# A change to a kernel

A Trainium2 kernel in raw Bass. Each change is traced through the code before it is run; then its result is given, and at the end why.

## The inputs

The reference program's inputs, by name, type and shape:

~~~text
x: float32 [2500, 256]
src: int32 [40000]
dst: int32 [40000]
edge_weight: float32 [40000]
L0_gnn_W0: float32 [256, 256]
L0_gnn_al0: float32 [8, 32]
L0_gnn_ar0: float32 [8, 32]
L0_gnn_b0: float32 [256]
L0_gnn_W1: float32 [256, 256]
L0_gnn_al1: float32 [8, 32]
L0_gnn_ar1: float32 [8, 32]
L0_gnn_b1: float32 [256]
L2_gnn_wn0: float32 [256, 512]
L2_gnn_wr0: float32 [256, 512]
L2_gnn_b0: float32 [512]
L2_gnn_wn1: float32 [512, 256]
L2_gnn_wr1: float32 [512, 256]
L2_gnn_b1: float32 [256]
L2_gnn_wn2: float32 [256, 128]
L2_gnn_wr2: float32 [256, 128]
L2_gnn_b2: float32 [128]
L2_gnn_dw0: float32 [128, 256]
L2_gnn_db0: float32 [256]
L2_gnn_dw1: float32 [256, 512]
L2_gnn_db1: float32 [512]
L2_gnn_dw2: float32 [512, 256]
L2_gnn_db2: float32 [256]
L3_gnn_W: float32 [4, 256, 64]
L3_gnn_a: float32 [4, 1, 128]
~~~

## The kernel

This version passes the check below. Parts that the changes do not touch are left out, as marked.

~~~python
import concourse.bass as bass
from concourse import mybir
from contextlib import ExitStack
P = 128
N = 2500
E = 40000
D = 256
NT = (N + P - 1) // P
NP = NT * P
LAST = N - (NT - 1) * P
NCH = (E + P - 1) // P
NG = (NCH + P - 1) // P
CENTRE = NP // 2
FAR = 1.0e6
BIG = float(2 ** 60)
# ... lines 16 to 22 stand in the diff
    def __init__(self, eng, sem):
        self.eng, self.sem, self.base, self.n = eng, sem, 0, 0
    def __call__(self, ins):
        ins.then_inc(self.sem, 1)
        self.n += 1
        return ins
    def wait(self):
        self.eng.wait_ge(self.sem, self.base + self.n)
    def begin(self, i, per):
        self.start, self.per = self.base + self.n, per
        self.base, self.n = self.start + i * per, 0
    def end(self, trips):
        assert self.n == self.per, (self.n, self.per)
        self.base, self.n = self.start + trips * self.per, 0
def build(nc, x, src, dst, ew, gat0, gat1, sage, dec, gat3, out):
    f32, f16, bf16, i32 = mybir.dt.float32, mybir.dt.float16, mybir.dt.bfloat16, mybir.dt.int32
    ALU, ACT, AX = mybir.AluOpType, mybir.ActivationFunctionType, mybir.AxisListType
    ds = bass.ds
    top = ExitStack()
    with top:
        def sb(name, shape, dt, ctx=top):
            return ctx.enter_context(nc.sbuf_tensor(name, shape, dt))
        names = [0]
        used = []
        class Phase(ExitStack):
            def sb(self, name, shape, dt):
                names[0] += 1
                return self.enter_context(nc.sbuf_tensor(f"{name}_{names[0]}", shape, dt))
# ... lines 51 to 53 left out
            def sem(self, name):
                names[0] += 1
                handle = nc.alloc_semaphore(f"{name}_{names[0]}")
                self.callback(lambda: used.append(handle))
                return handle
# ... lines 59 to 65 left out
        C = sb("C", [P, NT * NP], f16)
        HB = sb("HB", [P, NT * 264], f32)
        R = sb("R", [P, NT * 528], f32)
        Rh = R[:, :].bitcast(f16)
        ident = sb("ident", [P, P], f32)
        ident16 = sb("ident16", [P, P], f16)
# ... lines 72 to 74 left out
        XB = R[:, 0:NT * D]
# ... lines 76 to 78 left out
        wd = nc.dram_tensor("wd", [D * D, 1], f32, kind="Internal").ap()
        xd = nc.dram_tensor("xd", [P, NT * D], f32, kind="Internal").ap()
        rowd = nc.dram_tensor("rowd", [8, NP], f32, kind="Internal").ap()
# ... lines 82 to 92 left out
        def hold(eng, sem, value):
            eng.wait_ge(sem, value)
            eng.sem_inc(dum, 1)
        def chunk(value, most):
            return nc.s_assert_within(value, 0, most, skip_runtime_bounds_check_because=
                                      "a range of chunks starts below NCH and is at most NCH or four chunks long")
        def rows_in(eng, dest, dram, sem):
            eng.dma_start(dest[:, 0:(NT - 1) * D].rearrange("p (t f) -> p t f", f=D),
                          dram[0:(NT - 1) * P, :].rearrange("(t p) f -> p t f", p=P)).then_inc(sem, 16)
            eng.dma_start(dest[0:LAST, (NT - 1) * D:NT * D], dram[(NT - 1) * P:N, :]).then_inc(sem, 16)
        with Phase() as ph:
            raw = [ph.sb(f"raw{i}", [P, NG * P], dt) for i, dt in enumerate((i32, i32, f32))]
# ... lines 105 to 119 left out
            s_xz, s_set, s_in, s_rf, s_t, s_ev, s_lohi, s_all, s_iota, s_z, s_st, s_v = (
                ph.sem(n) for n in ("xz", "set", "in", "rf", "t", "ev", "lohi", "all", "iota", "z", "st", "v"))
# ... lines 122 to 148 left out
            def _(sp):
                sp.wait_ge(s_set, 4)
                full = NCH - 1 - (NG - 1) * P
                for q, a in enumerate((src, dst, ew)):
# ... lines 153 to 157 left out
                    sp.dma_start(raw[q][full:full + 1, (NG - 1) * P:(NG - 1) * P + E - (NCH - 1) * P],
                                 a[(NCH - 1) * P:E].rearrange("(c j) -> c j", c=1)).then_inc(s_in, 16)
                sp.dma_start(wd.rearrange("(p c) a -> p (c a)", p=P), zero[:, :]).then_inc(s_st, 16)
# ... lines 161 to 175 left out
            def _(v):
                ch = Chain(v, s_v)
# ... lines 178 to 240 left out
                ch(v.tensor_tensor(fours, lh[:, 1, :], first, ALU.subtract))
# ... lines 242 to 258 left out
                ch(v.tensor_tensor(table[:, 2 * NT:3 * NT], acc, row[:, 4, :], ALU.subtract))
# ... lines 260 to 264 left out
                ch(v.tensor_tensor(row[:, 5, 2:3], whi, wlo, ALU.subtract))
# ... lines 266 to 271 left out
        with Phase() as ph:
            node16 = ph.sb("node16", [P, NP], f16)
            ohs = ph.sb("ohs", [P, 4, NP], f16)
            ohd = ph.sb("ohd", [P, 4, P], f16)
# ... lines 276 to 280 left out
            s_c, s_oh, s_used, s_out, s_same, s_late, s_abs, s_kdone = (
                ph.sem(n) for n in ("c", "oh", "used", "out", "same", "late", "abs", "kd"))
            s_key = [ph.sem(f"key{w}") for w in range(2)]
            s_x = ph.sem("x")
# ... lines 285 to 288 left out
            bank = lambda b, side: acc[:, b + NB * (side == 1 and b in OWN), :]
            DR = (NCH + 4 * NT - 1) // (4 * NT)
            @block.gpsimd
            def _(g):
                g.iota(node16[:, :], pattern=[[1, NP]], base=-CENTRE, channel_multiplier=0,
# ... lines 294 to 299 left out
                with g.Fori(0, NT * DR // 2) as j:
                    for w in range(2):
# ... lines 302 to 304 left out
                        g.tensor_tensor(same[:, w, :, :], keyr[:, w, :, :],
                                        keyT[:, ds(i * 4, 4)].unsqueeze(2).to_broadcast([P, 4, P]),
                                        ALU.subtract).then_inc(s_same, 1)
# ... lines 308 to 321 left out
            def _(a):
                a.sem_inc(s_late, 8)
                a.sem_inc(s_kdone, 2)
                with a.Fori(0, NT // 2) as half:
                    for side in range(2):
                        t = half * 2 + side
                        fours = a.value_load(table[0:1, ds(t + NT, 1)], min_val=2, max_val=NCH)
                        before = a.value_load(table[0:1, ds(t + 2 * NT, 1)], min_val=0, max_val=NT * NCH)
                        for r in range(DR):
# ... lines 331 to 336 left out
                            for u in range(4):
                                a.activation(same[:, r % 2, u, :], junk[:, u, :], ACT.Relu, bias=1.0, scale=-1.0,
                                             accum_out=late[:, ds(n * 4 + u, 1)]).then_inc(s_late, 1)
                        hold(a, s_used, (before + fours) * 4 + 4)
                        for b in SHARED + OWN:
                            dest = C[:, :].rearrange("p (s d) -> p s d", d=NP)[:, b * PERBANK:(b + 1) * PERBANK, ds(t * P, P)]
                            a.activation(dest, bank(b, side).rearrange("p (s d) -> p s d", d=P), ACT.Copy).then_inc(s_out, 1)
# ... lines 344 to 359 left out
            def _(pe):
                pe.sem_inc(s_used, 4)
                pe.sem_inc(s_out, NB + 1)
                with pe.Fori(0, NT // 2) as half:
                    for side in range(2):
                        t = half * 2 + side
                        fours = pe.value_load(table[0:1, ds(t + NT, 1)], min_val=2, max_val=NCH)
                        before = pe.value_load(table[0:1, ds(t + 2 * NT, 1)], min_val=0, max_val=NT * NCH)
                        def four(i, opening):
                            for u in range(4):
                                pe.wait_ge(s_oh, (before + i) * 8 + u * 2 + 2)
                                for s in range(NT):
                                    b, q = divmod(s, PERBANK)
                                    first_ = opening and u == 0 and q == 0
                                    if first_ and b in [OWN[0]] + SHARED:
                                        pe.wait_ge(s_out, t * NB + 1 + (b in SHARED and 1 + SHARED.index(b)))
                                    m = pe.matmul(bank(b, side)[:, q * P:(q + 1) * P], ohs[:, u, s * P:(s + 1) * P],
                                                  ohd[:, u, :], start=first_, stop=True, skip_group_check=True)
# ... lines 378 to 381 left out
        with Phase() as ph:
            s_w = ph.sem("w")
# ... lines 384 to 388 left out
        X2 = R[:, NT * D:2 * NT * D]
        def skewed(eng, first, step, last):
            first(0, 0)
            with eng.Fori(0, (NT - 2) // 6) as i:
# ... lines 393 to 398 left out
        def norm_memory(ph):
            return {**{n: ph.sb(n, [P, w * NT], f32) for n, w in (("st", 6), ("mv", 2), ("sd", 1), ("nmr", 1))},
                    **{n: ph.sem(n) for n in ("s_add", "s_bn", "s_mv", "s_sd", "s_rs")}}
# ... lines 402 to 428 left out
        def attention(gat, nh, dh, split, norm, sgn, AB, scatter):
            K = D // P
            W2 = D + 2 * nh
            ABv = AB[:, 0:NT * 2 * nh].rearrange("p (t c) -> p t c", c=2 * nh)
            with Phase() as ph:
# ... lines 434 to 438 left out
                rT = ph.sb("rT", [nh, NP], f32)
# ... lines 440 to 442 left out
                psR = [ph.ps(f"psR{u}", [nh, P]) for u in range(2)]
                s_w, s_wx, s_xn, s_T, s_xT, s_M, s_out, s_v, s_rd = (
                    ph.sem(n) for n in ("w", "wx", "xn", "T", "xT", "M", "out", "v", "rd"))
                block = ph.enter_context(nc.Block())
                @block.sync
                def _(sp):
                    if split:
                        for h in range(nh):
# ... lines 451 to 461 left out
                    sp.dma_start(rowd[0:nh, :], rT[:, :]).then_inc(s_rd, 16)
                    sp.wait_ge(s_rd, 16)
                @block.vector
                def _(v):
                    ch = Chain(v, s_v)
                    v.wait_ge(s_w, 16 * (3 * nh if split else 3))
# ... lines 468 to 471 left out
                    for k in range(K):
                        for j in range(2):
                            last = v.tensor_reduce(Wx[:, k, D + j * nh:D + (j + 1) * nh],
# ... lines 475 to 481 left out
                    def turned(t, u):
                        hold(v, s_T, t + 3)
                        hold(v, s_M, t + 1)
                        v.tensor_copy(xT[:, u, :], psT[u][:, :]).then_inc(s_xT, 1)
                    def result(t, u):
                        hold(v, s_M, t + 3)
                        v.tensor_copy(AB[:, ds(t * 2 * nh, 2 * nh)], psH[u][:, D:W2]).then_inc(s_out, 1)
# ... lines 489 to 492 left out
                    def step(t, before, u):
                        turned(t, u)
                        result(before, 1 - u)
                    skewed(v, turned, step, result)
                @block.scalar
                def _(a):
                    if norm:
                        norm_scalar(a, m_)
                    with a.Fori(0, NT // 2) as i:
                        for u in range(2):
                            t = i * 2 + u
                            hold(a, s_T, t + 1)
                            if norm:
                                a.activation(xn[:, u, :], XB[:, ds(t * D, D)], ACT.Relu, bias=m_["nmr"][:, ds(t, 1)],
                                             scale=m_["sd"][:, ds(t, 1)]).then_inc(s_xn, 1)
                            else:
                                a.activation(xn[:, u, :], HB[:, ds(t * D, D)], ACT.Copy).then_inc(s_xn, 1)
                @block.tensor
                def _(pe):
                    pe.sem_inc(s_T, 2)
                    pe.sem_inc(s_M, 2)
# ... lines 514 to 518 left out
                            m = pe.transpose(psT[u][:, k * P:(k + 1) * P], xn[:, u, k * P:(k + 1) * P], ident[:, :])
                        m.then_inc(s_T, 1)
                    def product(t, u):
                        hold(pe, s_xT, t + 3)
                        hold(pe, s_out, t * 4 + 4)
                        for k in range(K):
                            pe.matmul(psH[u][:, :], xT[:, u, k * P:(k + 1) * P], Wx[:, k, :], start=k == 0, stop=k == K - 1)
                        for k in range(K):
                            m = pe.matmul(psR[u][:, :], Wx[:, k, D + nh:W2], xT[:, u, k * P:(k + 1) * P],
                                          start=k == 0, stop=k == K - 1)
                        m.then_inc(s_M, 1)
                    def step(t, before, u):
                        turn(t, u)
                        product(before, 1 - u)
                    skewed(pe, turn, step, product)
            cw = dh + 1
            S2 = nh * 2 * cw
            UV = Rh[:, 0:NT * 2 * S2].rearrange("p (t l c) -> p t l c", l=2, c=S2)
            VP = HB[:, :].bitcast(f16)[:, 0:NT * S2].rearrange("p (t l c) -> p t l c", l=2, c=S2 // 2)
            TH = NT * nh
            heads = Phase()
            with heads as hp:
# ... lines 541 to 546 stand in the diff
                    tt2 = ph.sb("tt2", [P, TH], f32)
                    top1, most = ph.sb("top1", [P, nh + 1], f32), ph.sb("most", [P, nh + 1], f32)
                    kap = ph.sb("kap", [P, 1], f32)
                    F = ph.sb("F", [P, 2, S2], f32)
                    s_vp, s_v, s_top, s_all, s_e, s_ex, s_fac, s_F, s_FV, s_hi, s_lo = (
                        ph.sem(n) for n in ("vp", "v", "top", "all", "e", "ex", "fac", "F", "FV", "hi", "lo"))
                    block = ph.enter_context(nc.Block())
                    th = lambda q: q[:, :].rearrange("p (t h) -> p t h", h=nh)
                    cv, rv = ABv[:, :, 0:nh], ABv[:, :, nh:2 * nh]
                    def side(eng, t, u, w, q, s_done):
                        Fv = F[:, u, :].rearrange("p (h w c) -> p h w c", w=2, c=cw)
                        Ht = HB[:, ds(t * D, D)].rearrange("p (h d) -> p h d", d=dh)
                        qt = q[:, ds(t * nh, nh)].unsqueeze(2)
                        hold(eng, s_lo, t + 1)
                        eng.tensor_tensor(Fv[:, :, w, 0:dh], Ht, qt.to_broadcast([P, nh, dh]), ALU.mult).then_inc(s_done, 1)
                        eng.tensor_copy(Fv[:, :, w, dh:cw], qt).then_inc(s_done, 1)
                    @block.gpsimd
                    def _(g):
                        g.wait_ge(s_top, 1)
                        g.partition_all_reduce(most[:, :], top1[:, :], P, bass.bass_isa.ReduceOp.max).then_inc(s_all, 1)
                        g.wait_ge(s_fac, 1)
                        with g.Fori(0, NT // 2) as i:
                            for u in range(2):
                                side(g, i * 2 + u, u, 1, V, s_FV)
                    @block.vector
                    def _(v):
                        ch = Chain(v, s_v)
                        ch(v.tensor_scalar(th(XC), cv, float(sgn), None, ALU.mult))
                        ch(v.tensor_scalar(th(cB), cv, BIG, None, ALU.mult))
                        if not split:
                            ch(v.tensor_scalar(th(cN), cv, -BIG, None, ALU.mult))
                        ch(v.tensor_reduce(top1[:, nh:nh + 1], hmax[:, :], AX.X, ALU.max))
                        ch.wait()
                        ch(v.tensor_scalar(XC[:, TH - nh:TH], XC[:, TH - nh:TH], padneg[:, 0:1], None, ALU.add))
                        ch.wait()
                        ch(v.tensor_reduce(top1[:, 0:nh], XC[:, :].rearrange("p (t h) -> p h t", h=nh), AX.X, ALU.max))
                        ch.wait()
                        v.sem_inc(s_top, 1)
                        v.wait_ge(s_all, 1)
                        A = most[:, 0:nh].unsqueeze(1).to_broadcast([P, NT, nh])
                        ch(v.tensor_tensor(th(XC), th(XC), A, ALU.subtract))
                        ch(v.tensor_tensor(th(tt), rv, A, ALU.add if sgn > 0 else ALU.subtract))
                        ch(v.tensor_scalar(kap[:, :], most[:, nh:nh + 1], 1.0, None, ALU.max))
                        ch.wait()
                        if sgn > 0:
                            ch(v.tensor_scalar(tt2[:, :], tt[:, :], -(1 - SLOPE), 0.0, ALU.mult, ALU.min))
                            ch.wait()
                            ch(v.tensor_scalar(tt[:, :], tt[:, :], 1 - SLOPE, 0.0, ALU.mult, ALU.min))
                        else:
                            ch(v.tensor_scalar(tt2[:, :], tt[:, :], 1 - SLOPE, 0.0, ALU.mult, ALU.max))
                            ch.wait()
                            ch(v.tensor_scalar(tt[:, :], tt[:, :], -(1 - SLOPE), 0.0, ALU.mult, ALU.max))
                            ch.wait()
                            ch(v.tensor_scalar(tt2[:, :], tt2[:, :], 80.0, None, ALU.min))
                            ch(v.tensor_scalar(tt[:, :], tt[:, :], 80.0, None, ALU.min))
                        ch(v.reciprocal(kap[:, :], kap[:, :]))
                        ch.wait()
                        v.tensor_scalar(kap[:, :], kap[:, :], TOP * LO, None, ALU.mult).then_inc(s_e, 1)
                        v.wait_ge(s_ex, 4)
# ... lines 606 to 611 stand in the diff
                            hold(v, s_hi, t + 1)
                            v.scalar_tensor_tensor(UV[:, ds(t, 1), 1, :], UV[:, ds(t, 1), 0, :], -LO,
                                                   F[:, u, :].unsqueeze(1), ALU.mult, ALU.add).then_inc(s_lo, 1)
                        def step(t, before, u):
                            side(v, t, u, 0, U, s_F)
                            low(before, 1 - u)
                        skewed(v, lambda t, u: side(v, t, u, 0, U, s_F), step, low)
                    @block.scalar
                    def _(a):
                        a.wait_ge(s_e, 1)
                        a.activation(U[:, :], XC[:, :], ACT.Exp).then_inc(s_ex, 1)
                        a.activation(V[:, :], XC[:, :], ACT.Exp, scale=SLOPE).then_inc(s_ex, 1)
                        a.activation(F1[:, :], tt[:, :], ACT.Exp).then_inc(s_ex, 1)
                        a.activation(F2[:, :], tt2[:, :], ACT.Exp).then_inc(s_ex, 1)
                        def high(t, u):
                            hold(a, s_F, t * 2 + 2)
                            hold(a, s_FV, t * 2 + 2)
                            a.activation(UV[:, ds(t, 1), 0, :], F[:, u, :].unsqueeze(1), ACT.Copy,
                                         scale=1 / LO).then_inc(s_hi, 1)
                        def plain(t, u):
                            if not split:
                                hold(a, s_lo, t + 3)
                                uv = Rh[:, ds(t * 2 * S2, 2 * S2)].rearrange("p (l h w c) -> p l h w c", l=2, w=2, c=cw)
                                vp = HB[:, :].bitcast(f16)[:, ds(t * S2, S2)].rearrange("p (l h c) -> p l h c", l=2, c=cw)
                                a.activation(vp, uv[:, :, :, 1], ACT.Copy, scale=-1.0).then_inc(s_vp, 1)
                        def step(t, before, u):
# ... lines 638 to 643 stand in the diff
                RG = 10
                NB = (RG + 2) // 3
                SG = 4
                on_act = [[s for s in range(NT) if split or s % SG < SG - 1 or (p, s) in MORE_ON_ACT] for p in range(PARTS)]
                compared = lambda h, p, s: (h * sum(map(len, on_act)) + sum(map(len, on_act[:p])) +
                                            sum(q < s for q in on_act[p]))
                assert RG == TP * (2 if split else 1)
                with Phase() as ph:
                    rows = ph.sb("rows", [P, 2, W], f32)
                    Rm = ph.sb("Rm", [P, SG, W], bf16)
                    M = ph.sb("M", [P, SG, W], f16)
                    Mn = ph.sb("Mn", [P, SG, W], f16) if split else None
                    tl = ph.sb("tl", [P, RG, cw if split else 2 * cw], f32)
                    stash = None if split else ph.sb("stash", [P, TP, dh], f32)
                    q1 = ph.sb("q1", [P, TP, cw], f32)
                    rec = ph.sb("rec", [P, TP], f32)
                    if scatter:
                        wi, wv = ([ph.sb(f"{n}{w}", [P, 1], dt) for w in range(2)] for n, dt in (("wi", i32), ("wv", f32)))
# ... lines 662 to 669 stand in the diff
                    def banks(b, l):
# ... lines 671 to 681 stand in the diff
                        hold(eng, s_row[p % 2], (h * (PARTS // 2) + p // 2 + 1) * 16)
                    def parts_in_order(eng, steps, rest):
                        def body(h, opening):
                            for p in range(PARTS):
                                landed(eng, h, p)
                                steps(h, p, 0, SG)
                                before = (h, p - 1) if p else None if opening else (h - 1, PARTS - 1)
                                rest(h, p, before)
                        body(0, True)
                        return body
                    @block.scalar
                    def _(a):
# ... lines 694 to 701 stand in the diff
                            q = h * PARTS + p
                            hold(a, s_P, (q + 1) * NT + SG)
                            hold(a, s_E, q + 2)
                            for r, n, part in banks(p % 2, 1):
                                ins = a.activation(tl[:, r:r + n, :], part, ACT.Copy, scale=1 / LO)
                            ins.then_inc(s_tl, 1)
                        def rest(h, p, before):
                            if before:
                                evacuate(*before)
                            steps(h, p, SG, NT)
                        body = parts_in_order(a, steps, rest)
                        with a.Fori(1, nh) as h:
                            body(h, False)
# ... lines 715 to 728 stand in the diff
                                g, u = (h * PARTS + p) * NT + s, s % SG
                                Cs = C[:, s * NP + p * W:s * NP + (p + 1) * W]
# ... lines 731 to 747 stand in the diff
                            factor = lambda Fq: Fq[:, :].rearrange("p (t h) -> p t h", h=nh)[
                                :, p * TP:(p + 1) * TP, ds(h, 1)].to_broadcast([P, TP, cw])
                            xu, xv = (tl[:, 0:TP, :], tl[:, TP:2 * TP, :]) if split else (tl[:, :, 0:cw], tl[:, :, cw:2 * cw])
                            room = HB[:, 0:NT * nh * cw] if split else R[:, :]
                            room = room.rearrange("p (t c) -> p t c", t=NT)
                            held = not split and p == 0
                            o = stash[:, :, :] if held else room[:, p * TP:(p + 1) * TP, ds(h * cw, dh)]
                            def add():
                                hold(v, s_tl, q + 1)
                                for r, n, part in banks(p % 2, 0):
                                    ch(v.tensor_tensor(tl[:, r:r + n, :], part, tl[:, r:r + n, :], ALU.add))
                            def scale():
                                ch.wait()
                                ch(v.tensor_tensor(xv, xv, factor(F2), ALU.mult))
                                ch(v.tensor_tensor(q1[:, :, :], xu, factor(F1), ALU.mult))
                            def both():
                                ch.wait()
                                v.tensor_tensor(q1[:, :, :], q1[:, :, :], xv, ALU.add).then_inc(s_E, 1)
                            def weight():
                                hold(v, s_E, q + 3)
                                ch(v.tensor_scalar(rec[:, :], q1[:, :, dh], 1e-30, None, ALU.max))
# ... lines 769 to 771 left out
                            def mean():
                                ch.wait()
                                ch(v.tensor_tensor(o, q1[:, :, 0:dh], rec[:, :].unsqueeze(2).to_broadcast([P, TP, dh]),
                                                   ALU.mult))
                            def unstash():
                                ch.wait()
                                ch(v.tensor_copy(room[:, 0:TP, ds(h * cw, dh)], stash[:, :, :]))
                            stages = [add, scale, both, weight, inverse, mean]
                            return stages, [unstash] if not split and p == 1 else []
                        def rest(h, p, before):
                            stages, last = evacuation(*before) if before else ([], [])
                            steps(h, p, SG, NT, stages + last)
                        body = parts_in_order(v, steps, rest)
                        with v.Fori(1, nh) as h:
                            ch.begin(h - 1, PARTS * (NB + 5) + (0 if split else 1))
                            body(h, False)
                            ch.end(nh - 1)
                        stages, last = evacuation(nh - 1, PARTS - 1)
                        for stage in stages + last:
                            stage()
                    @block.tensor
                    def _(pe):
                        pe.sem_inc(s_P, SG)
                        with pe.Fori(0, nh) as h:
                            for p in range(PARTS):
# ... lines 797 to 803 stand in the diff
                                        lhsT = (M, Mn)[side][:, s % SG, (r % TP) * P:(r % TP + 1) * P]
# ... lines 805 to 810 stand in the diff
                                                          VP[:, s, :, ds(h * cw, cw)], start=False, stop=True,
                                                          skip_group_check=True)
                                    m.then_inc(s_P, 1)
                    if scatter:
                        @block.gpsimd
                        def _(g):
                            lo = g.value_load(table[0:1, 3 * NT:3 * NT + 1], min_val=0, max_val=NCH - 1)
                            n = g.value_load(table[0:1, 3 * NT + 1:3 * NT + 2], min_val=1, max_val=(NCH + 3) // 4)
                            def write(i, w, c, opening):
                                g.tensor_copy(wi[w][:, :], widx[:, ds(c, 1)]).then_inc(s_wc, 1)
                                g.tensor_copy(wv[w][:, :], ewT[:, ds(c, 1)]).then_inc(s_wc, 1)
                                if not opening:
                                    hold(g, s_wd, i * 16)
                                hold(g, s_wc, i * 2 + 2)
                                g.indirect_dma_start(out=wd[:, :], out_offset=bass.IndirectOffsetOnAxis(ap=wi[w][:, :], axis=0),
                                                     in_=wv[w][:, :], in_offset=None, bounds_check=D * D - 1,
                                                     oob_is_err=False).then_inc(s_wd, 16)
                            write(0, 0, lo, True)
                            write(1, 1, chunk(lo + 1, NG * P - 1), False)
                            with g.Fori(1, n * 2) as i:
                                for w in range(2):
                                    write(i * 2 + w, w, chunk(lo + i * 2 + w, NG * P - 1), False)
                            hold(g, s_wd, n * 64)
        def elu(source, dest, bias_dram, nh, twice, around=None, residual=None):
            cw = D // nh + 1
# ... lines 836 to 838 left out
            with Phase() as ph:
                bias = ph.sb("bias", [P, D], f32)
                e = ph.sb("e", [P, 2, BW], f32)
                s_b, s_v, s_in, s_e, s_ee, s_o = (ph.sem(n) for n in ("b", "v", "in", "e", "ee", "o"))
# ... lines 843 to 850 left out
                if around:
                    around(ph, block, s_in, lambda i: (s_o, order.index((i, rounds - 1)) + 1))
                @block.vector
                def _(v):
                    if bias_dram is not None:
                        v.wait_ge(s_b, 16)
                    def take(n):
                        i, w = order[n]
                        if w == 0:
                            yh = y(i).rearrange("p (t h c) -> p t h c", c=cw - 1, h=nh)
                            room = source.rearrange("p (t c) -> p t c", t=NT)[:, i * TB:(i + 1) * TB, 0:nh * cw]
                            src_ = room.rearrange("p t (h c) -> p t h c", c=cw)[:, :, :, 0:cw - 1]
                            for j in range(TB):
                                if bias_dram is not None:
                                    v.tensor_tensor(yh[:, j], src_[:, j], bias[:, :].rearrange("p (h c) -> p h c", c=cw - 1),
# ... lines 866 to 869 left out
                        else:
                            v.wait_ge(s_o, order.index((i, 0)) + 1)
# ... lines 872 to 874 left out
                    def finish(n):
# ... lines 876 to 878 left out
                        if more:
                            v.wait_ge(residual[1], 16)
                            v.scalar_tensor_tensor(y(i), y(i), 0.0, residual[0][:, i * BW:(i + 1) * BW], ALU.max,
                                                   ALU.add).then_inc(s_v, 1)
                        else:
                            v.tensor_scalar(y(i), y(i), 0.0, -1.0, ALU.max, ALU.add).then_inc(s_v, 1)
                        v.wait_ge(s_ee, n + 1)
                        v.wait_ge(s_v, n + 1)
# ... lines 887 to 903 left out
        def load_residual(ph, block, read, done):
            s_z, s_in = ph.sem("z"), ph.sem("rows")
# ... lines 906 to 913 left out
        elu(R[:, :], HB, gat0[3], 8, False)
        attention(gat1[0:3], 8, 32, False, False, 1, AB, False)
        elu(R[:, :], HB, gat1[3], 8, False, load_residual)
        late_.close()
        K = D // P
        with Phase() as ph:
# ... lines 920 to 924 left out
            s_w, s_xn, s_T, s_xT, s_M, s_out = (ph.sem(n) for n in ("w", "xn", "T", "xT", "M", "out"))
            block = ph.enter_context(nc.Block())
            @block.sync
            def _(sp):
                sp.dma_start(Wl[:, :, :], wd.rearrange("(k p c) a -> p k (c a)", p=P, c=D)).then_inc(s_w, 16)
            @block.vector
            def _(v):
# ... lines 932 to 934 left out
                def turned(t, u):
                    hold(v, s_T, t + 3)
                    hold(v, s_M, t + 1)
                    v.tensor_copy(xT[:, u, :], psT[u][:, :]).then_inc(s_xT, 1)
                def result(t, u):
                    hold(v, s_M, t + 3)
                    v.tensor_tensor(XB[:, ds(t * D, D)], XB[:, ds(t * D, D)], psH[u][:, :], ALU.add).then_inc(s_out, 1)
                def step(t, before, u):
                    turned(t, u)
                    result(before, 1 - u)
                skewed(v, turned, step, result)
            @block.scalar
            def _(a):
                norm_scalar(a, m_)
                with a.Fori(0, NT // 2) as i:
                    for u in range(2):
                        t = i * 2 + u
                        hold(a, s_T, t + 1)
                        a.activation(xn[:, u, :], XB[:, ds(t * D, D)], ACT.Relu, bias=m_["nmr"][:, ds(t, 1)],
                                     scale=m_["sd"][:, ds(t, 1)]).then_inc(s_xn, 1)
            @block.tensor
            def _(pe):
                pe.sem_inc(s_T, 2)
                pe.sem_inc(s_M, 2)
# ... lines 959 to 965 left out
                def product(t, u):
# ... lines 967 to 970 left out
                    m.then_inc(s_M, 1)
# ... lines 972 to 978 left out
        SP = R[:, NT * D:2 * NT * D].bitcast(f16)
        sg = Phase()
        sg.__enter__()
        scale_ = sg.sb("scale", [P, 1], f32)
        rdk = sg.sb("rdk", [P, NT], f32)
        def parts(w, source, scaled):
            SPv = SP[:, 0:NT * 2 * w].rearrange("p (t l c) -> p t l c", l=2, c=w)
            with Phase() as ph:
                PU = 4
                L = ph.sb("L", [P, PU, w], f32)
                lsc = ph.sb("lsc", [P, 1], f32)
                mx, mxa = ph.sb("mx", [P, 1], f32), ph.sb("mxa", [P, 1], f32)
                s_v, s_m, s_a, s_s, s_h, s_L, s_lo = (ph.sem(n) for n in ("v", "m", "a", "s", "h", "L", "lo"))
# ... lines 992 to 998 left out
                def _(v):
                    ch = Chain(v, s_v)
# ... lines 1001 to 1015 left out
                    v.sem_inc(s_lo, 1)
                    with v.Fori(0, NT // PU) as i:
                        for u in range(PU):
                            t = i * PU + u
                            hold(v, s_lo, i * PU + 1)
                            v.tensor_scalar(L[:, u, :], source[:, ds(t * w, w)], lsc[:, 0:1], None, ALU.mult).then_inc(s_L, 1)
                        hold(v, s_L, i * PU + PU)
                        for u in range(PU):
                            t = i * PU + u
                            hold(v, s_h, t + 1)
                            v.scalar_tensor_tensor(SPv[:, ds(t, 1), 1, :], SPv[:, ds(t, 1), 0, :], -LO,
                                                   L[:, u, :].unsqueeze(1), ALU.mult, ALU.add).then_inc(s_lo, 1)
                @block.scalar
                def _(a):
                    a.wait_ge(s_s, 1)
                    with a.Fori(0, NT // PU) as i:
                        for u in range(PU):
                            t = i * PU + u
                            a.activation(SPv[:, ds(t, 1), 0, :], source[:, ds(t * w, w)].unsqueeze(1), ACT.Copy,
                                         scale=scale_[:, 0:1]).then_inc(s_h, 1)
            return SPv
        def neighbours(pe, psA, SPv, t, s0, s1, psD=None, ones=None):
            for s in range(s0, s1):
                lhsT = C[:, ds(t * P + s * NP, P)]
# ... lines 1040 to 1043 left out
        with Phase() as ph:
            m_ = norm_memory(ph)
            s_x, s_n = ph.sem("x"), ph.sem("n")
# ... lines 1047 to 1055 left out
            def _(a):
                norm_scalar(a, m_)
                for t in range(NT):
                    a.activation(HB[:, t * D:(t + 1) * D], XB[:, t * D:(t + 1) * D], ACT.Relu, bias=m_["nmr"][:, t:t + 1],
                                 scale=m_["sd"][:, t:t + 1]).then_inc(s_n, 1)
# ... lines 1061 to 1063 left out
        with Phase() as ph:
# ... lines 1065 to 1068 left out
            ones = ph.sb("ones", [P, 1], f16)
            tl = ph.sb("tl", [P, 2, D], f32)
# ... lines 1071 to 1078 left out
            s_c, s_w, s_A, s_tl, s_own, s_mean, s_T, s_xT, s_1, s_hT, s_O, s_out, s_v = (
                ph.sem(n) for n in ("c", "w", "A", "tl", "own", "mean", "T", "xT", "1", "hT", "O", "out", "v"))
# ... lines 1081 to 1085 left out
            def _(sp):
                for j, w in enumerate((wn0, wr0)):
                    sp.dma_start(W0[:, j * K:(j + 1) * K, :], w.rearrange("(k p) f -> p k f", p=P)).then_inc(s_w, 16)
                for j, w in enumerate((wn1, wr1)):
# ... lines 1090 to 1094 left out
            def _(pe):
# ... lines 1096 to 1098 left out
                def total(t, u, s0=0, s1=NT):
                    if s0 == 0:
                        hold(pe, s_mean, t + 1)
                    m = neighbours(pe, psA[u], SPv, t, s0, s1, psD[u][:, :], ones[:, :])
                    if s1 == NT:
# ... lines 1104 to 1141 left out
            def _(a):
                a.sem_inc(s_T, 2)
                a.sem_inc(s_O, 2)
                def own(t, u):
                    hold(a, s_T, t + 1)
                    a.activation(xs[:, u, D:2 * D], HB[:, ds(t * D, D)], ACT.Copy).then_inc(s_own, 1)
                def low(t, u):
                    hold(a, s_mean, t + 1)
                    hold(a, s_A, t + 1)
                    a.activation(tl[:, u, :], psA[u][:, D:2 * D], ACT.Copy, scale=1 / LO).then_inc(s_tl, 1)
                def copies(t, u):
                    hold(a, s_T, t + 3)
                    a.activation(xT[:, u, :], psT[:, :], ACT.Copy).then_inc(s_xT, 1)
# ... lines 1155 to 1169 left out
            def _(v):
                v.sem_inc(s_mean, 2)
                v.sem_inc(s_out, 2)
                def mean(t, u):
                    hold(v, s_tl, t + 1)
                    hold(v, s_xT, t + 1)
                    v.tensor_scalar(rdeg[:, ds(t, 1)], psD[u][:, :], 1.0, None, ALU.max).then_inc(s_v, 1)
                    v.tensor_tensor(xs[:, u, 0:D], psA[u][:, 0:D], tl[:, u, :], ALU.add).then_inc(s_v, 1)
                    hold(v, s_v, t * 4 + 2)
                    v.reciprocal(rdeg[:, ds(t, 1)], rdeg[:, ds(t, 1)]).then_inc(s_v, 1)
                    hold(v, s_v, t * 4 + 3)
                    v.tensor_scalar(xs[:, u, 0:D], xs[:, u, 0:D], rdeg[:, ds(t, 1)], 16 / TOP, ALU.mult, ALU.mult).then_inc(s_mean, 1)
                    v.sem_inc(s_v, 1)
# ... lines 1183 to 1195 left out
        with Phase() as ph:
            W2 = ph.sb("W2", [P, K, 2 * H2], f32)
            b2r = ph.sb("b2r", [P, H2], f32)
            tl = ph.sb("tl", [P, 2, D], f32)
# ... lines 1200 to 1204 left out
            s_w, s_A, s_tl, s_x, s_T, s_xT, s_O, s_out, s_v = (
                ph.sem(n) for n in ("w", "A", "tl", "x", "T", "xT", "O", "out", "v"))
            block = ph.enter_context(nc.Block())
            @block.sync
            def _(sp):
                for j, w in enumerate((wn2, wr2)):
# ... lines 1211 to 1213 left out
            def _(pe):
                pe.sem_inc(s_xT, 2)
                def total(t, u, s0=0, s1=NT):
                    if s0 == 0:
                        hold(pe, s_x, t + 1)
                    m = neighbours(pe, psA[u], SPv, t, s0, s1)
                    if s1 == NT:
# ... lines 1221 to 1246 left out
            def _(a):
                a.sem_inc(s_O, 2)
                def low(t, u):
                    hold(a, s_x, t + 1)
                    hold(a, s_A, t + 1)
                    a.activation(tl[:, u, :], psA[u][:, D:2 * D], ACT.Copy, scale=1 / LO).then_inc(s_tl, 1)
                def copy(t, u):
                    hold(a, s_T, t + 1)
                    hold(a, s_O, t + 1)
                    a.activation(xT[:, u, :], psT[u][:, :], ACT.Copy).then_inc(s_xT, 1)
# ... lines 1257 to 1261 left out
            def _(v):
                v.sem_inc(s_x, 2)
                v.sem_inc(s_out, 4)
                def layer(t, u):
                    hold(v, s_tl, t + 1)
                    hold(v, s_xT, t + 1)
                    v.tensor_tensor(xs[:, u, :], psA[u][:, 0:D], tl[:, u, :], ALU.add).then_inc(s_v, 1)
                    hold(v, s_v, t * 2 + 1)
                    v.scalar_tensor_tensor(xs[:, u, :], xs[:, u, :], rdk[:, ds(t, 1)], HB[:, ds(t * D, D)],
                                           ALU.mult, ALU.add).then_inc(s_v, 1)
                    hold(v, s_v, t * 2 + 2)
# ... lines 1273 to 1286 left out
        with Phase() as ph:
# ... lines 1288 to 1292 left out
            tl = ph.sb("tl", [P, 2, H2], f32)
# ... lines 1294 to 1304 left out
            s_w, s_A, s_tl, s_x, s_T, s_xT, s_0, s_h0, s_1, s_h1, s_O, s_out, s_v, s_y = (
                ph.sem(n) for n in ("w", "A", "tl", "x", "T", "xT", "0", "h0", "1", "h1", "O", "out", "v", "y"))
            s_xr = [ph.sem(f"xr{u}") for u in range(2)]
# ... lines 1308 to 1322 left out
            def three_deep(eng, step):
                step(0, 0, 0, layers=False, last=False)
                step(1, 0, 1, last=False)
                with eng.Fori(0, (NT // 2 - 1) // 3) as j:
# ... lines 1327 to 1332 left out
            def _(pe):
# ... lines 1334 to 1336 left out
                def total(t, u, s0=0, s1=NT):
                    if s0 == 0:
                        hold(pe, s_x, t + 1)
                    m = neighbours(pe, psA[u], SPv, t, s0, s1)
                    if s1 == NT:
# ... lines 1342 to 1383 left out
            def _(a):
# ... lines 1385 to 1387 left out
                def low(t, u):
                    hold(a, s_x, t + 1)
                    hold(a, s_A, t + 1)
                    a.activation(tl[:, u, :], psA[u][:, H2:2 * H2], ACT.Copy, scale=1 / LO).then_inc(s_tl, 1)
                def copy(t, u):
                    hold(a, s_T, t + 1)
                    hold(a, s_0, t + 1)
                    a.activation(xT[:, u, :], psT[:, :], ACT.Copy).then_inc(s_xT, 1)
# ... lines 1396 to 1419 left out
            def _(v):
                v.sem_inc(s_x, 2)
                v.sem_inc(s_out, 2)
                def layer(t, u):
                    hold(v, s_tl, t + 1)
                    hold(v, s_xT, t + 1)
                    v.tensor_tensor(xs[:, u, :], psA[u][:, 0:H2], tl[:, u, :], ALU.add).then_inc(s_v, 1)
                    hold(v, s_v, t * 2 + 1)
                    v.scalar_tensor_tensor(xs[:, u, :], xs[:, u, :], rdk[:, ds(t, 1)], HB[:, ds(t * D, H2)],
                                           ALU.mult, ALU.add).then_inc(s_v, 1)
                    hold(v, s_v, t * 2 + 2)
# ... lines 1431 to 1447 left out
        with Phase() as ph:
            G4 = 4
            psU = [ph.ps(f"psU{u}", [P, G4 * P], f16) for u in range(4)]
            psL = [ph.ps(f"psL{u}", [P, G4 * P], f16) for u in range(4)]
            s_t, s_u, s_l, s_m, s_st = (ph.sem(n) for n in ("t", "u", "l", "m", "st"))
            block = ph.enter_context(nc.Block())
            Cv = C[:, :].rearrange("p (s d) -> p s d", d=NP)
            groups = [(i, j, min(j + G4, NT)) for i in range(NT) for j in range(i, NT, G4)]
            @block.tensor
            def _(pe):
                for n, (i, j0, j1) in enumerate(groups):
# ... lines 1459 to 1467 left out
            def _(v):
                for n, (i, j0, j1) in enumerate(groups):
# ... lines 1470 to 1472 left out
            def _(a):
                for n, (i, j0, j1) in enumerate(groups):
                    a.wait_ge(s_t, n + 1)
                    k = 1 if j0 == i else 0
                    if j1 - j0 > k:
                        a.activation(Cv[:, j0 + k:j1, i * P:(i + 1) * P],
                                     psU[n % 4][:, k * P:(j1 - j0) * P].rearrange("p (s d) -> p s d", d=P),
                                     ACT.Copy).then_inc(s_u, 1)
# ... lines 1481 to 1490 left out
        with Phase() as last:
            xr = last.sb("xr", [P, NT * D], f32)
            s_xr, s_res = last.sem("xr"), last.sem("res")
# ... lines 1494 to 1524 left out
~~~

## The check

Each version is built for the chip and then run in the instruction-level simulator with its race detector on. The run must end, and the outputs must be finite and agree with the reference within bounds. A version can fail by a data race, a semaphore race, a deadlock, NaN or inf, wrong values, a read of memory that it has not written, or a refusal by the build. The simulator fills memory that was never written with NaN and refuses most reads of bytes that still belong to an earlier tile. The race detector takes semaphore waits and drains, with what follows from them, as order. Queue order serves between TensorE's matmuls and transposes, except in the row-tile case below; on another engine it does not order a compute instruction's write after an earlier compute instruction's read, whatever the distance. It also counts as data races, when nothing orders them, two engines on one PSUM bank and 32-partition quadrant, reads included; two matmuls from different row tiles of one tiling mode into one bank and quadrant; and two Pool instructions in which different Q7 cores both read or both write the same 16 partitions, the cores being counted from each operand's start partition. A wait on an engine's compute instruction covers its earlier compute instructions. Most reads of SBUF or PSUM bytes last written under another tensor's name are refused, padding included.

## Change 1, to the kernel above

~~~diff
--- before.py
+++ after.py
@@ -16,7 +16,7 @@
 LO = 2048.0
 TOP = 32768.0
 SLOPE = 0.2
-MORE_ON_ACT = {(1, 11)}
+MORE_ON_ACT = {(0, 7), (1, 11)}
 EPS = 1e-5
 OOB = 1 << 20
 class Chain:
@@ -541,6 +541,8 @@
                 cB = hp.sb("cB", [P, TH], f32)
                 cN = None if split else hp.sb("cN", [P, TH], f32)
                 F1, F2 = hp.sb("F1", [P, TH], f32), hp.sb("F2", [P, TH], f32)
+                TURNED = [t for t in range(NT) if not split or t % 5 in (1, 3)]
+                VS = hp.sb("VS", [P, len(TURNED), 2, S2 // 2], f16) if split else None
                 with Phase() as ph:
                     U, V = ph.sb("U", [P, TH], f32), ph.sb("V", [P, TH], f32)
                     XC, tt = ph.sb("XC", [P, TH], f32), ph.sb("tt", [P, TH], f32)
@@ -606,6 +608,10 @@
                         ch(v.tensor_scalar(U[:, :], U[:, :], kap[:, 0:1], None, ALU.mult))
                         ch(v.tensor_scalar(V[:, :], V[:, :], kap[:, 0:1], 1.0 if split else -1.0, ALU.mult, ALU.mult))
                         ch.wait()
+                        if split:
+                            turned = V[:, :].rearrange("p (a b h) -> p a b h", b=5, h=nh)[:, :, 1:4:2, :]
+                            ch(v.tensor_scalar(turned, turned, -1.0, None, ALU.mult))
+                            ch.wait()
                         v.sem_inc(s_lo, 2)
                         v.sem_inc(s_fac, 1)
                         def low(t, u):
@@ -638,6 +644,12 @@
                             high(t, u)
                             plain(before, 1 - u)
                         skewed(a, high, step, plain)
+                        if split:
+                            a.wait_ge(s_lo, NT + 2)
+                            uv = UV.rearrange("p t l (h w c) -> p t l h w c", w=2, c=cw)
+                            for n, t in enumerate(TURNED):
+                                a.activation(VS[:, n].rearrange("p l (h c) -> p l h c", c=cw), uv[:, t, :, :, 1], ACT.Copy,
+                                             scale=-1.0).then_inc(s_vp, 1)
                 PARTS = 4 if split else 2
                 TP = NT // PARTS
                 W = TP * P
@@ -662,8 +674,8 @@
                     XW = cw if split else 2 * cw
                     ps = [[ph.ps(f"ps{b}{j}", [P, 3 * 2 * XW]) for j in range(NB)] for b in range(2)]
                     s_row = [ph.sem(f"row{b}") for b in range(2)]
-                    s_R, s_M, s_cut, s_P, s_E, s_tl, s_v, s_wc, s_wd = (
-                        ph.sem(n) for n in ("R", "M", "cut", "P", "E", "tl", "v", "wc", "wd"))
+                    s_R, s_M, s_Mn, s_cut, s_P, s_E, s_tl, s_v, s_wc, s_wd = (
+                        ph.sem(n) for n in ("R", "M", "Mn", "cut", "P", "E", "tl", "v", "wc", "wd"))
                     block = ph.enter_context(nc.Block())
                     def region(b, r, l0=0, l1=2):
                         return ps[b][r // 3][:, (r % 3) * 2 * XW + l0 * XW:(r % 3) * 2 * XW + l1 * XW]
@@ -671,11 +683,20 @@
                         for j in range(NB):
                             n = min(3, RG - 3 * j)
                             yield 3 * j, n, ps[b][j][:, 0:n * 2 * XW].rearrange("p (r l c) -> p r l c", l=2, c=XW)[:, :, l, :]
+                    ONE = TURNED
+                    TWO = [s for s in range(NT) if s not in ONE]
+                    def cut(eng, q, s, wait):
+                        if s < 0:
+                            q, s = q - 1, s + NT
+                        steps, sem = (ONE, s_M) if s in ONE else (TWO, s_Mn)
+                        wait(eng, sem, (q + 2) * len(steps) + steps.index(s) + 1)
                     @block.sync
                     def _(sp):
                         with sp.Fori(0, nh) as h:
                             for p in range(PARTS):
-                                sp.wait_ge(s_M, (h * PARTS + p) * NT + NT)
+                                if TWO:
+                                    hold(sp, s_Mn, (h * PARTS + p + 1) * len(TWO))
+                                sp.wait_ge(s_M, (h * PARTS + p + 1) * len(ONE))
                                 sp.dma_start(rows[:, p % 2, :], rowd[ds(h, 1), p * W:(p + 1) * W].to_broadcast([P, W])
                                              ).then_inc(s_row[p % 2], 16)
                     def landed(eng, h, p):
@@ -694,8 +715,7 @@
                         def steps(h, p, s0, s1):
                             for s in range(s0, s1):
                                 if s in on_act[p]:
-                                    g = (h * PARTS + p) * NT + s
-                                    hold(a, s_M, g + 1 + 2 * NT - SG)
+                                    cut(a, h * PARTS + p, s - SG, hold)
                                     a.activation(Rm[:, s % SG, :], rows[:, p % 2, :], ACT.Relu,
                                                  bias=cB[:, ds(h + s * nh, 1)]).then_inc(s_R, 1)
                         def evacuate(h, p):
@@ -715,14 +735,16 @@
                         evacuate(nh - 1, PARTS - 1)
                     @block.vector
                     def _(v):
-                        v.sem_inc(s_M, 2 * NT)
+                        v.sem_inc(s_M, 2 * len(ONE))
+                        if TWO:
+                            v.sem_inc(s_Mn, 2 * len(TWO))
                         v.sem_inc(s_E, 2)
                         ch = Chain(v, s_v)
-                        def low_part(g, s, p):
+                        def low_part(h, p, s):
                             u = s % SG
-                            v.wait_ge(s_cut, g + 1)
+                            v.wait_ge(s_cut, (h * PARTS + p) * len(TWO) + TWO.index(s) + 1)
                             Cs = C[:, s * NP + p * W:s * NP + (p + 1) * W]
-                            v.tensor_tensor(Mn[:, u, :], Cs, M[:, u, :], ALU.subtract).then_inc(s_M, 1)
+                            v.tensor_tensor(Mn[:, u, :], Cs, M[:, u, :], ALU.subtract).then_inc(s_Mn, 1)
                         def steps(h, p, s0, s1, between=()):
                             between = list(between)
                             for s in range(s0, s1):
@@ -731,17 +753,17 @@
                                 if s in on_act[p]:
                                     v.wait_ge(s_R, compared(h, p, s) + 1)
                                     v.wait_ge(s_P, g + 1)
-                                    v.tensor_tensor(M[:, u, :], Rm[:, u, :], Cs, ALU.min).then_inc(s_cut if split else s_M, 1)
+                                    v.tensor_tensor(M[:, u, :], Rm[:, u, :], Cs, ALU.min).then_inc(s_M if s in ONE else s_cut, 1)
                                 else:
                                     v.wait_ge(s_P, g + 1)
                                     v.scalar_tensor_tensor(M[:, u, :], rows[:, p % 2, :], cN[:, ds(h + s * nh, 1)], Cs,
                                                            ALU.is_gt, ALU.mult).then_inc(s_M, 1)
-                                if split and s:
-                                    low_part(g - 1, s - 1, p)
+                                if s - 1 in TWO:
+                                    low_part(h, p, s - 1)
                                 if between:
                                     between.pop(0)()
-                            if split and s1 == NT:
-                                low_part(g, s, p)
+                            if s1 == NT and s in TWO:
+                                low_part(h, p, s)
                             assert not between
                         def evacuation(h, p):
                             q = h * PARTS + p
@@ -797,7 +819,7 @@
                                 q = h * PARTS + p
                                 hold(pe, s_E, q + 1)
                                 for s in range(NT):
-                                    pe.wait_ge(s_M, q * NT + s + 1 + 2 * NT)
+                                    cut(pe, q, s, lambda eng, sem, value: eng.wait_ge(sem, value))
                                     for r in range(RG):
                                         first = s == 0 and r % 3 == 0
                                         side = r // TP if split else 0
@@ -805,6 +827,10 @@
                                         rhs = UV[:, s, :, ds(h * (2 * cw) + side * cw, XW)]
                                         m = pe.matmul(region(p % 2, r), lhsT, rhs, start=first, stop=True,
                                                       skip_group_check=True)
+                                        if split and side and s in TURNED:
+                                            m = pe.matmul(region(p % 2, r), C[:, s * NP + p * W + (r % TP) * P:][:, 0:P],
+                                                          VS[:, TURNED.index(s), :, ds(h * cw, cw)], start=False, stop=True,
+                                                          skip_group_check=True)
                                         if not split:
                                             both = region(p % 2, r).rearrange("p (l c) -> p l c", l=2)
                                             m = pe.matmul(both[:, :, cw:2 * cw], C[:, s * NP + p * W + r * P:][:, 0:P],
~~~

### Trace

1. Hunks in order.
- `MORE_ON_ACT` gains (0, 7), which changes the non-split `on_act[0]`.
- `TURNED` and `VS` [P, len(TURNED), 2, S2 // 2] f16 are added; `VS` exists for split only.
- Vector negates part of `V` when split.
- ScalarE fills `VS` after `skewed` and increments `s_vp`.
- Semaphore `s_Mn` is added.
- `ONE`, `TWO` and `cut` are added; the sync waits change.
- ScalarE's wait before writing `Rm` goes through `cut`.
- Vector's initial increments change. `low_part` takes (h, p, s), counts `s_cut` over `TWO` and increments `s_Mn`.
- The `M` write increments `s_M` for `ONE` and `s_cut` for `TWO`; the calls of `low_part` are limited to `TWO`.
- PE waits through `cut`.
- PE gets an extra matmul of `C` with `VS` for split, side 1, turned s.

2. Constants: NT = 20, SG = 4. Split gives PARTS = 4, TP = 5, W = 640, RG = 10. `TURNED` for split is 1, 3, 6, 8, 11, 13, 16, 18 (8 tiles), and `TWO` is 0, 2, 4, 5, 7, 9, 10, 12, 14, 15, 17, 19 (12 tiles). Non-split gives `ONE` = 0..19 and `TWO` = [].

3. Non-split counts. For part q and step s, `cut` waits (q + 2) * 20 + s + 1. The old PE value q * NT + s + 1 + 2 * NT is the same. For ScalarE at q = 1, s = 2, `cut` gets -2, becomes q = 0, s = 18, and waits 40 + 19 = 59. The old value was 22 + 1 + 40 - 4 = 59. The sync wait (q + 1) * 20 equals the old one. `s_Mn` is never waited on: `if TWO` guards the sync wait, and `cut` picks `s_M` for every step in `ONE`. These close.

4. Does (0, 7) break the comparison counts? `compared` sums over `on_act`, and ScalarE's `if s in on_act[p]` uses the same lists, so `s_R` increments and waits move together. `Rm` slot 3 is written at s = 7 after `cut` of step 3. At part 1 the slot is written again at s = 11 after step 7 of that part, which follows Vector's read at part 0, step 7. M for step 7 still waits `s_P` at g + 1. Closed by `v.wait_ge(s_R, compared(h, p, s) + 1)`.

5. Negation of `V`. The view has a = 4, b = 5 and picks 1:4:2, which is b = 1 and 3, matching t % 5 in (1, 3). Writes to `V` before it are covered by the `ch.wait()` above, and a `ch.wait()` follows before `s_fac`, on which Pool starts. The `Chain` is not inside a loop here, so its count stays consistent. Closed.

6. `VS` fill. `s_lo` starts at 2 and gains one per `low`, so NT + 2 = 22 means all 20 low halves are written; the high halves are earlier because each `low` holds `s_hi`. `uv[:, t, :, :, 1]` is [P, 2, nh, cw], and the `VS[:, n]` view is the same shape. The operands are SBUF f16 on ScalarE, which is legal. For turned t, `UV` holds -V·H at w = 1, so `scale=-1.0` makes `VS` = +V·H. All of `VS` is written before the comparison block, since its index runs over all of `TURNED` and all l, h, c. Whether the left-out code after this block adds a barrier is not shown; separate blocks carry the same dependency for `UV`.

7. Space. The split call is in left-out lines, so its live set cannot be formed. `VS` is 8 * 2 * (S2 // 2) * 2 bytes, about 8.3 KB, while a split comparison phase has `rows`, `Rm`, `M` and `Mn` at 5120 bytes each against 10240 each for the three non-split ones. That is 20480 against 30720, so the growth stays below the non-split phase as far as the printed tensors show.

8. Split semaphores. All steps are on ScalarE. Part 0: s = 0 increments `s_cut` to 1. At s = 1, M increments `s_M` (16 to 17), then `low_part(h, p, 0)` waits `s_cut` >= 1 and raises `s_Mn` from 24 to 25. PE at s = 0 waits `s_Mn` >= 2 * 12 + 1 = 25, and at s = 1 waits `s_M` >= 2 * 8 + 1 = 17. At s = 19, `low_part` runs at the tail with `s_cut` >= 12. At q = 1, s = 0, PE waits 36 + 1 = 37, which is the 13th increment. The two counts are each exact, and no cycle appears: Vector waits `s_P` >= g + 1 with SG pre-added, as before.

9. ScalarE reuse of `Rm`. At s = 4 it waits `s_Mn` for step 0, whose `low_part` waited `s_cut` of the M write that read `Rm`. At s = 5 it waits `s_M` for step 1, posted by the reader itself. Closed.

10. What does PE multiply on a turned step, side 1? The intended identity is (C - M)·V = M·(-V) + C·V. The added matmul supplies C·V from `VS`; the first matmul must therefore use M with the negated `UV`. The stationary operand is `lhsT = (M, Mn)[side][:, s % SG, (r % TP) * P:(r % TP + 1) * P]`. The hunks end at old line 803 and resume at 805, both with offset 22, so this line 804 is untouched. For r = 5, `side` = 5 // 5 = 1, so `lhsT` is `Mn`, turned or not.

11. Who writes `Mn` for a turned step? Only `low_part` writes `Mn`, and it is called under `if s - 1 in TWO` or `s in TWO`. First trips at h = 0, p = 0: step 0 writes slot 0. Step 1 is turned and writes only `M` slot 1. PE passes `s_M` >= 17 and at r = 5 reads `Mn[:, 1, 0:128]`. The first write to `Mn` slot 1 belongs to s = 5, and Vector's M step for s = 5 itself waits `s_P` >= 6, which with SG = 4 needs PE to finish steps 0 and 1. So on every schedule the read comes before any write of these bytes.

12. Could something else fill `Mn` slot 1? `Mn` is a fresh `ph.sb` of this phase, with no memset in the printed lines of the block. Its bytes are either never written or last written under another tensor's name, hence refused. Slot 3 at s = 3 is in the same state. At s = 6, slot 2 holds step 2's low part, a stale but finite factor that would give wrong values later.

13. Could it be a race first? The later writer of slot 1 waits on `s_P` covering PE's read, and a stale slot's earlier writer is ordered by PE's earlier `cut` waits on `s_Mn`. So this is an uninitialised read, not a race.

14. Weighing. The non-split layers should run as before. The split layer is expected to stop at head 0, part 0, step 1, region 5, where PE reads `Mn` slot 1 before anyone has written it. That is certain on every schedule. Wrong values would follow only behind that read.

Verdict before the run: it reads memory that it has not written, or goes out of bounds (chance of passing: 3 in 100).

### Result

The version read memory that it had not written, or went out of bounds.

~~~text
RuntimeError: Attempt to read data for sbuf tensor Mn_453 (id: 190) accessed memory that's potentially conflicting with
  - xT_282 (line 50, 
~~~

## Trying a fix

Steps 10 and 11 found it: the message's `Mn_453` is the `Mn` that PE reads on a turned step, and its unwritten slot still belongs to `xT_282`; the message is cut after "line 50". A repair must give PE `M` wherever `low_part` does not run.

~~~diff
--- before.py
+++ after.py
@@ -824,5 +824,5 @@
                                         first = s == 0 and r % 3 == 0
                                         side = r // TP if split else 0
-                                        lhsT = (M, Mn)[side][:, s % SG, (r % TP) * P:(r % TP + 1) * P]
+                                        lhsT = (M, Mn)[side and s in TWO][:, s % SG, (r % TP) * P:(r % TP + 1) * P]
                                         rhs = UV[:, s, :, ds(h * (2 * cw) + side * cw, XW)]
                                         m = pe.matmul(region(p % 2, r), lhsT, rhs, start=first, stop=True,
~~~

On a turned step both sides now read `M`, which `cut` covers through `s_M`, so the sum becomes C·V - M·V. Elsewhere `Mn` is read after `s_Mn`, and no count or tile changes. The remaining risk is rounding in that difference, magnified by `F2`; it cancels exactly when `M` equals `C` and the sum before it is zero. A pass is likely. Chance of passing: 88 in 100.

The patched version passed the check.

The run confirms the cause: the version now passes, although the patched version was not run on a chip. The patch cures the fault, since side 1 of a turned step computes C·V - M·V, as the change intended. It adds no wait and gives up no part of the change. The run does not isolate the other hunks, such as `(0, 7)` or `s_Mn`, and says nothing of accuracy beyond the check's bounds. That `F2` magnifies the rounding rests on the `sgn` of the split call, which stands in left-out lines: in the printed code the exponent `tt2` is at most 0 for `sgn > 0`, where `F2` magnifies nothing, and lies between 0 and 80 otherwise.

## Why change 1 failed

The rule that decides the case comes from the check: most reads of bytes last written under another tensor's name are refused, PE's matmul read of `Mn` among them. Before the change, `low_part` ran for every split step and posted `s_M` after writing `Mn`, and PE waited for that count, so the slot it read always held that step's low part. A chip would be harmed by the code's own logic: it would multiply leftover bytes, or at s = 6 the low part of step 2, into the result.

The trace in hindsight. The verdict was right, and step 11 decided it, on the unchanged `lhsT` of step 10 and the waits counted in step 8. The result settles step 12's either/or in favour of bytes last written under another name. Two steps rest partly on unseen lines: step 6 on what closes a phase, step 7 on a sum of printed tensors only. The build did reach the simulator, so space was no obstacle. Step 12's second fault, slot 2 stale at s = 6, comes from the same line; the patched version does not have it.

To carry over. When a change stops producing a buffer for some loop steps and adds a substitute term, check that the consumer's operand selection for exactly those steps was changed too, and ask who last wrote each slot it still reads.
